# A change to a kernel

A Trainium2 kernel in raw Bass. Each change is traced through the code before it is run; then its result is given, and at the end why.

## The inputs

From the reference program:

~~~python
kernel_name = 'mk_xattn_ffn_d2_seqx_r2_1b20c8'
~~~

The reference program's inputs, by name, type and shape:

~~~text
x: float32 [8, 512, 512]
ctx_1024: float32 [8, 120, 512]
L0_xattn_Wq: float32 [512, 512]
L0_xattn_bq: float32 [512]
L0_xattn_Wk: float32 [512, 512]
L0_xattn_bk: float32 [512]
L0_xattn_Wv: float32 [512, 512]
L0_xattn_bv: float32 [512]
L0_ffn_rhs: float32 [512, 512]
L1_xattn_w_q: float32 [512, 512]
L1_xattn_w_k: float32 [512, 512]
L1_xattn_w_v: float32 [512, 512]
L1_xattn_w_o: float32 [512, 512]
L1_ffn_gate_w: float32 [9, 512]
L1_ffn_dyn_gate_w: float32 [8, 256, 512]
L1_ffn_dyn_up_w: float32 [8, 256, 512]
L1_ffn_dyn_down_w: float32 [8, 512, 256]
L1_ffn_sh_gate_w: float32 [1, 1024, 512]
L1_ffn_sh_up_w: float32 [1, 1024, 512]
L1_ffn_sh_down_w: float32 [1, 512, 1024]
~~~

## The kernel

This version passes the check below. Parts that the changes do not touch are left out, as marked.

~~~python
import concourse.bass as bass
from concourse import mybir
from contextlib import ExitStack
import math
f32 = mybir.dt.float32
f16 = mybir.dt.float16
bf16 = mybir.dt.bfloat16
u32 = mybir.dt.uint32
ALU = mybir.AluOpType
ACT = mybir.ActivationFunctionType
AX = mybir.AxisListType
P = 128
B, S, D = 8, 512, 512
J = 120
T = B * S
NT = T // P
# ... lines 17 to 19 left out
HEADS, DH = 16, 32
HC = P // DH
E = 8
IE, IS = 256, 1024
CAP = 640
# ... lines 25 to 27 left out
CT = CAP // P
# ... lines 29 to 36 left out
def need(eng, sem, n):
    if isinstance(n, int) and n <= 0:
        return
    if isinstance(sem, Again):
        sem, n = sem.handle, sem.reached + n
    eng.wait_ge(sem, n)
class Again:
    def __init__(self, handle, reached):
        self.handle, self.reached = handle, reached
# ... lines 46 to 52 left out
class Scope:
# ... lines 54 to 56 left out
    def sb(self, name, shape, dt=f32):
        return self.ctx.enter_context(self.nc.sbuf_tensor(self.stage + name, shape, dt))
    def ps(self, name, shape, dt=f32):
        return self.ctx.enter_context(self.nc.psum_tensor(self.stage + name, shape, dt))
    def sem(self, name):
        handle = self.nc.alloc_semaphore(self.stage + name)
        Scope.semaphores.append(handle)
        return handle
# ... lines 65 to 72 left out
        last = pe.matmul(out, lhs(a, k), rhs(b, k), start=n == 0, stop=n == len(terms) - 1)
# ... lines 74 to 91 left out
    def before(self, dve, u, read=None):
# ... lines 93 to 112 left out
def front(g, io, m, banks):
    LEAD, LAG = 8, 7
    NH = JB // 2
    KN, QS = HC * KC * J, HC * KC * P // 2
# ... lines 117 to 131 left out
    rsum = m.sb("rsum", [P, 4, 1])
    rinv = m.sb("rinv", [P, 4, 1])
    pT = g.late(8 * D + 2 * J, [P, 2, 2, P], f16)
    lst = m.sb("lst", [P, 4, 6])
# ... lines 136 to 140 left out
    scale = m.sb("scale", [P, 4, 1])
# ... lines 142 to 145 left out
    yq = g.late(7 * D, [P, D])
# ... lines 147 to 179 left out
    ctx_in, bias_in = [m.sem(f"ctx_in{n}") for n in range(2)], m.sem("bias_in")
# ... lines 181 to 185 left out
    b_hi, b_lo, b_prod, col_mm, col_ok, dot_ok, cb_hi, cb_lo = (
        m.sem(n) for n in ("b_hi", "b_lo", "b_prod", "col_mm", "col_ok", "dot_ok", "cb_hi", "cb_lo"))
    m_mm, m_hi, m_lo, b_mm, b_ok = (m.sem(n) for n in ("m_mm", "m_hi", "m_lo", "b_mm", "b_ok"))
    j_mm, j_f, j_hi, j_lo = (m.sem(n) for n in ("j_mm", "j_f", "j_hi", "j_lo"))
    id0, memsets, consts, rounds = m.sem("id0"), m.sem("memsets"), m.sem("consts"), m.sem("rounds")
    r_s1, r_s2, r_q, r_dg, r_mm, r_out, r_bc, r_b = (
        m.sem(n) for n in ("r_s1", "r_s2", "r_q", "r_dg", "r_mm", "r_out", "r_bc", "r_b"))
    k_out = m.sem("k_out")
    id16_ok = m.sem("id16_ok")
    zero_out = m.sem("zero_out")
# ... lines 196 to 209 left out
    def counted(kinds, n):
        return sum(kind in kinds for kind, _ in jobs[:n + 1])
# ... lines 212 to 231 left out
    def sync(sp):
        def half(n):
# ... lines 234 to 259 left out
        weight("L1_wqT")
        sp.wait_ge(memsets, 2)
        for n in range(CAP // P):
# ... lines 263 to 268 stand in the diff
            tiles(3 + n, slice(16 + 4 * n, 20 + 4 * n))
        for h in range(2):
            sp.wait_ge(j_hi, upto("k1", h))
            sp.wait_ge(j_lo, upto("k1", h))
            for b in range(TB * h, TB * h + TB):
                rows = io["k_rows"][b].rearrange("p q (k n) -> p (q k) n", k=KC)
                sp.dma_start(rows, g.k1[:, :, :, b * J:(b + 1) * J].rearrange("p q k n -> p (q k) n")).then_inc(k_out, 16)
        sp.wait_ge(k_out, 16 * B)
        packed_keys(sp, g, io, 0)
    def gpsimd(pool):
        pool.memset(g.ident[:, :], 0.0).then_inc(id0, 1)
        pool.memset(ones, 1.0).then_inc(memsets, 1)
        pool.memset(eps4[:, :], EPS).then_inc(consts, 1)
        pool.memset(half4[:, :], -0.5).then_inc(consts, 1)
        pool.memset(gain4[:, :], SC0 / WS).then_inc(consts, 1)
        pool.memset(g.half[:, :], -0.5).then_inc(consts, 1)
        pool.memset(g.eps[:, :], EPS).then_inc(consts, 1)
        pool.memset(g.one[:, :], 1.0).then_inc(consts, 1)
        pool.memset(g.ws[:, :], WS).then_inc(consts, 1)
        pool.wait_ge(id0, 1)
        pool.affine_select(out=g.ident[:, :], in_=g.ident[:, :], compare_op=ALU.not_equal, fill=1.0,
                           base=0, pattern=[[-1, P]], channel_multiplier=1).then_inc(id0, 1)
        pool.memset(yq[:, :], 0.0).then_inc(memsets, 1)
        pool.wait_ge(consts, 7)
# ... lines 293 to 301 left out
        def first_residual(u):
            if live(u):
                pool.wait_ge(a["y_ok"], u + 1)
                pool.tensor_tensor(g.x[:, u, :], g.x[:, u, :], y[:, u % 2], ALU.add).then_inc(a["x_new"], 1)
        def inverse_root(u):
            if live(u):
# ... lines 308 to 312 left out
                pool.tensor_tensor(lrstd[:, e], lve[:, e], g.half[:, 0:1], ALU.pow).then_inc(q["root"], 1)
        def row_scale(u):
            if live(u):
                e = u % 4
                pool.wait_ge(q["root"], u + 1)
                pool.wait_ge(q["scale"], u + 1)
                need(pool, q["y_ok"], u - 3)
                pool.tensor_tensor(ysc[:, e], scale[:, e], lrstd[:, e], ALU.mult).then_inc(q["ysc"], 1)
        def second_residual(u):
            if live(u):
                pool.wait_ge(q["y_ok"], u + 1)
                pool.tensor_tensor(g.x[:, u, :], g.x[:, u, :], yq[:, :], ALU.add).then_inc(q["x_new"], 1)
# ... lines 325 to 333 left out
    def scalar(act):
# ... lines 335 to 371 left out
        def job_high(n):
            kind, ix = jobs[n]
            rows, cols = shape(kind)
            hi = job_parts(kind, ix)[0]
# ... lines 376 to 461 left out
    def vector(dve):
# ... lines 463 to 493 left out
        def first_keys_low(mm):
            hi, lo = m0_parts(mm, 0)
# ... lines 496 to 535 left out
        def job_low(n):
            kind, ix = jobs[n]
            rows, cols = shape(kind)
            hi, lo = job_parts(kind, ix)
# ... lines 540 to 574 left out
        def maximum(u):
            if live(u):
                dve.wait_ge(a["sim"], u + 1)
                dve.tensor_reduce(nmax[:, u % 4], sim[:, u % 2], AX.X, ALU.max, negate=True).then_inc(a["max"], 1)
# ... lines 579 to 582 left out
        def inverse_sum(u):
            if live(u):
                dve.wait_ge(a["exp"], u + 1)
                need(dve, a["y_ok"], u - 3)
                dve.reciprocal(rinv[:, u % 4], rsum[:, u % 4]).then_inc(a["sum"], 1)
        def second_statistics(u):
            if live(u):
                dve.wait_ge(a["x_new"], u + 1)
                dve.bn_stats(lst[:, u % 4], g.x[:, u, :]).then_inc(q["stats"], 1)
        def second_aggregate(u):
            if live(u):
# ... lines 594 to 596 left out
                dve.bn_aggr(lmv[:, u % 4], lst[:, u % 4]).then_inc(q["aggr"], 1)
        def largest(u):
            if live(u):
                dve.wait_ge(q["xc"], u + 1)
                dve.tensor_reduce(amax[:, u % 4], xc[:, :], AX.X, ALU.max, apply_absolute_value=True).then_inc(q["amax"], 1)
        def row_scale(u):
            if live(u):
                dve.wait_ge(q["amax"], u + 1)
                need(dve, q["ysc"], u - 3)
                dve.tensor_scalar(scale[:, u % 4], amax[:, u % 4], 1e-12 * EPS ** 0.5, -1 / 127.0, ALU.max,
                                  ALU.mult).then_inc(q["scale"], 1)
        def inverse_scale(u):
            if live(u):
                dve.wait_ge(q["scale"], u + 1)
                need(dve, q["xr"], u - 3)
                dve.reciprocal(inv[:, u % 4], scale[:, u % 4]).then_inc(q["inv"], 1)
        def rescaled(u):
            if live(u):
# ... lines 615 to 621 stand in the diff
        def step(t):
            if -8 <= t < -4:
                first_keys_low(t + 8)
            if job_at(t - 1) is not None and jobs[job_at(t - 1)][0] == "v0":
# ... lines 626 to 672 left out
        dve.wait_ge(bias_in, 48)
        dve.tensor_copy(bsp[:, 0], bqk[:, :, :]).then_inc(b_hi, 1)
        dve.tensor_tensor(bprod[:, :], bqk[:, 0, :], bqk[:, 1, :], ALU.mult).then_inc(b_prod, 1)
        dve.wait_ge(b_hi, 1)
# ... lines 677 to 691 left out
    def tensor(pe):
        for half in range(2):
# ... lines 694 to 810 left out
        def outputs(u):
            if live(u):
                b = u // TB
                if u == 0:
                    pe.wait_ge(r_b, 1)
# ... lines 816 to 821 left out
        def integers_transposed(u):
            if live(u):
# ... lines 824 to 827 left out
                if u == 0:
                    pe.wait_ge(id16_ok, 1)
# ... lines 830 to 864 left out
                keys(ring[mm][:, 0:NH], mm, 0, 1).then_inc(m_mm, 1)
            yield from step(t)
        return step_first
# ... lines 868 to 874 stand in the diff
    done.a, done.q, done.j_mm, done.j_hi, done.j_lo, done.jobs = a, q, j_mm, j_hi, j_lo, counted(REAL, NJ - 1)
    return done
def tokens(eng, g, io, b, c, done):
    for i in range(TB):
        src = io["xt_tiles"][b * TB + i, :, :].rearrange("p (a n) -> p a n", n=P)
        eng.dma_start(g.xs[:, c, :, :, i * P:(i + 1) * P].rearrange("p q k n -> p (q k) n"), src).then_inc(done, 16)
def attention1(g, io, m, banks, f):
    LEAD, LAG = 6, 5
    PLACE = (1, 0, 2, 3)
    SM = 7 * D + KC * HC * J
# ... lines 885 to 891 left out
    rsum = g.early(SM + 2 * HEADS, [P, 2, HEADS])
# ... lines 893 to 916 left out
    def sync(sp):
        sp.wait_ge(f.j_mm, f.jobs)
        sp.dma_start(gwf[:, :, :], io["gwT"].rearrange("(k p) n -> p k n", p=P)).then_inc(gw_in, 16)
        def step(t):
            if live(t) and t % TB == 3:
                b = t // TB
                if b + 1 < B:
                    need(sp, c4["s_mm"], KC * TB * b)
                    if b == 0:
                        sp.wait_ge(f.a["exp"], NT)
                        sp.wait_ge(f.q["y_ok"], NT)
# ... lines 928 to 1001 left out
    def vector(dve):
# ... lines 1003 to 1073 left out
        def logits(u):
# ... lines 1075 to 1169 left out
    def tensor(pe):
# ... lines 1171 to 1246 left out
        def product(u, half):
            if not live(u):
                return
            if half == 0:
# ... lines 1251 to 1253 left out
                if u == 0:
                    pe.wait_ge(f.q["y_ok"], NT)
# ... lines 1256 to 1302 left out
    done = State()
    done.steps = range(-LEAD, NT + LAG)
    done.engines = sync, gpsimd, scalar, vector, tensor
    done.xs_in, done.w_lo, done.rows_out, done.gt_out = xs_in, w_lo, rows_out, gt_out
    done.q_mm, done.q_lo, done.xt_mm, done.y_mm, done.of, done.g_tr, done.g_lo, done.l_mm, done.l_ok = (
# ... lines 1308 to 1313 stand in the diff
BIG = 1e30
OFF = float(1 << 20)
class Route:
    def __init__(self, sem, g):
        word = [6 * D + IS // P * D]
        def sb(shape, dt=f32):
            tile = g.land(word[0], shape, dt)
            word[0] += math.prod(shape[1:]) // (2 if dt == bf16 else 1)
            return tile
        A = lambda name: sb([P, NT, E])
        V = lambda name: sb([P, NT, 1])
# ... lines 1325 to 1336 stand in the diff
        tri = sb([P, P], bf16)
# ... lines 1338 to 1376 stand in the diff
                act.activation(ex[:, :, :], diff[:, :, :], ACT.Exp, scale=-1 / WS).then_inc(exp_out.handle, 1)
            if unit == 2 * TOPK:
                for k in range(1, TOPK):
                    need(act, exp_in, TOPK + k)
                    act.activation(pk[k - 1][:, :, :], pk[k - 1][:, :, :], ACT.Exp, scale=1 / WS).then_inc(exp_out.handle, 1)
            if unit == 2 * TOPK + 5:
# ... lines 1383 to 1389 stand in the diff
        def counted_wait(pe):
            need(pe, counted, 1)
        def pieces(dve, bank):
            chained = [0]
            def link(ins):
                chained[0] += 1
                ins.then_inc(done.handle, 1)
                need(dve, done, chained[0])
# ... lines 1398 to 1404 stand in the diff
            link(ts(rev[:, :, :], erow[:, :, :], -1.0, float(E), ALU.mult, ALU.add))
            for k in range(TOPK):
                link(reduce(thr[k][:, :, :], sm[:, :, :], AX.X, ALU.max))
                link(tt(eq[:, :, :], sm[:, :, :], wide(thr[k]), ALU.is_equal))
                link(tt(pr[:, :, :], eq[:, :, :], rev[:, :, :], ALU.mult))
                link(reduce(mx[:, :, :], pr[:, :, :], AX.X, ALU.max))
# ... lines 1411 to 1416 left out
                ts(diff[:, :, :], fac[:, :, :], 0.0, None, ALU.max).then_inc(exp_in.handle, 1)
# ... lines 1418 to 1428 left out
            for k in range(1, TOPK):
                tt(pk[k - 1][:, :, :], thr[k][:, :, :], thr[0][:, :, :], ALU.subtract).then_inc(exp_in.handle, 1)
# ... lines 1431 to 1449 left out
            dve.tensor_copy(selb[:, :, :], sel[:, :, :]).then_inc(sel_ok.handle, 1)
# ... lines 1451 to 1454 left out
            dve.tensor_copy(counts[:, :, :, :], bank).then_inc(counted.handle, 1)
# ... lines 1456 to 1470 left out
            tt(full[:, :, :], full[:, :, :], mx[:, :, 0:1].to_broadcast([P, NT, E + 1]), ALU.subtract).then_inc(exp_in.handle, 1)
            yield
            need(dve, exp_out, 2 * TOPK)
            link(reduce(z[:, :, :], full[:, :, :], AX.X, ALU.add))
            link(reduce(sd[:, :, :], full[:, :, 0:E], AX.X, ALU.add))
            link(dve.reciprocal(z[:, :, :], z[:, :, :]))
            link(ts(z[:, :, :], z[:, :, :], 1 / (WS * HS), None, ALU.mult))
            link(tt(g.gsh[:, :, :], full[:, :, E:E + 1], z[:, :, :], ALU.mult))
            link(tt(sd[:, :, :], sd[:, :, :], z[:, :, :], ALU.mult))
# ... lines 1480 to 1499 stand in the diff
    sp.dma_start(to[:, 0:KC * IE].rearrange("p (k n) -> p k n", k=KC),
                 io["dyn_gT"][e, :, :].rearrange("(k p) n -> p k n", p=P)).then_inc(done.handle, 16)
    sp.dma_start(to[:, KC * IE:2 * KC * IE].rearrange("p (k n) -> p k n", k=KC),
                 io["dyn_uT"][e, :, :].rearrange("(k p) n -> p k n", p=P)).then_inc(done.handle, 16)
    sp.dma_start(to[:, 2 * KC * IE:WN].rearrange("p (k n) -> p k n", k=IE // P),
                 io["dyn_dT"][e, :, :].rearrange("(k p) n -> p k n", p=P)).then_inc(done.handle, 16)
def gather_rows(pool, g, io, e):
    for n in range(CT):
        pool.indirect_dma_start(
            out=g.ex_rows[:, e % 2, n, :], out_offset=None, in_=io["xn_rows"],
            in_offset=bass.IndirectOffsetOnAxis(ap=g.ex_slots[:, e * CT + n, 0:1], axis=0)).then_inc(g.ex_x_in[e % 2].handle, 16)
def shared(g, io, sem, banks, f, t):
    NC = IS // P
    HS2 = S // 2
    SEVEN = 3 * NC
# ... lines 1515 to 1526 left out
    c1, u2, u3, u4 = (g.old(30 * D + n * HS2, [P, HS2]) for n in range(4))
    tok = g.old(20 * D, [P, 2, 2, 4, 2, HS2], f16)
    t_raw, t_new = g.old(16 * D, [P, 2, S]), g.old(18 * D, [P, 4, HS2])
    ps_g, ps_u, ps_y = (banks[0], banks[2]), (banks[1], banks[3]), banks[4:8]
    part = [[b[:, n * HS2:(n + 1) * HS2] for b in banks[0:4]] for n in range(2)]
    s = {n: sem() for n in ("g_mm", "u_mm", "silu", "hf", "h_hi", "h_lo", "d_mm", "y_ok", "warm", "wd_hi", "wd_lo", "kept", "w0_hi", "w0_lo",
# ... lines 1533 to 1542 stand in the diff
        if b <= SEVEN // NC:
            need(eng, s["u_mm"], NC * b)
        else:
            need(eng, s["prod"], 7 * NC * b - 7 * SEVEN)
    def sync(sp):
        def step(b):
            if 0 <= b < B - 1:
# ... lines 1550 to 1555 stand in the diff
                    cs = slice(n * NC // 2, (n + 1) * NC // 2)
                    sp.dma_start(wd_raw[:, cs], down_rows[:, cs]).then_inc(wd_in[n].handle, 16)
                return
            if b >= 1:
                for i in range(TB):
                    need(sp, s["y_ok"], TB * (b - 1) + i + 1)
                    sp.dma_start(io["out"][bass.ds(((b - 1) * TB + i) * P, P), :], res[:, i]).then_inc(out_done.handle, 16)
            if b < B:
# ... lines 1564 to 1566 left out
                need(sp, out_done, 16 * TB * b)
                sp.dma_start(res[:, :, :], io["x_rows"][b * S:(b + 1) * S, :].rearrange("(i p) n -> p i n", p=P)) \
                    .then_inc(s["back"].handle, 16)
            if b == 0:
                for c in range(NC):
# ... lines 1572 to 1577 stand in the diff
        need(sp, t.xt_mm, NT)
        step(-1)
        yield
        for b in range(B + 1):
            step(b)
            yield "rows" if b == B - 1 else None
    def gpsimd(pool):
        need(pool, t.y_mm, NT)
        need(pool, t.o_mm, KC * NT)
        need(pool, t.l_mm, NT)
        need(pool, t.g_tr, NT)
# ... lines 1589 to 1598 stand in the diff
    def scalar(act):
        need(act, t.q_mm, NT)
        need(act, t.w_lo, B)
        act.activation(sg[:, 0, 0:1], g.half[:, 0:1], ACT.Silu).then_inc(s["warm"].handle, 1)
# ... lines 1603 to 1610 left out
        for v in range(SEVEN):
# ... lines 1612 to 1614 left out
            act.activation(sg[:, c % 2], ps_g[c % 2][:, :], ACT.Silu, scale=1 / WS).then_inc(s["silu"].handle, 1)
# ... lines 1616 to 1618 left out
            if v - 1 in SUMS_AT:
                n = SUMS_AT[v - 1]
                need(act, s["sums"], 5 * n + 4)
                act.activation(sums[:, 0, :, :, n * P:(n + 1) * P], s_new[:, :, :, :], ACT.Copy, scale=WS).then_inc(s["sums_hi"].handle, 1)
# ... lines 1623 to 1625 left out
            if b == 0:
# ... lines 1627 to 1629 left out
                act.activation(wd[:, 0, c], wd_raw[:, c], ACT.Copy, scale=WS).then_inc(s["wd_hi"].handle, 1)
            if b == 1 and c == 1:
                need(act, s["d_mm"], NC)
                need(act, s["wd_lo"], NC)
                for i in range(TB):
                    act.activation(kept[:, i], ps_y[i][:, :], ACT.Copy).then_inc(s["kept"].handle, 1)
            yield
        need(act, s["sums"], 5 * NC)
        for v in range(SEVEN, B * NC):
# ... lines 1639 to 1647 left out
            if b == B - 1 and c < 3:
                need(act, g.ex_w_in[0], 48)
                act.activation(g.ex_w0[:, 0, PARTS[c]], g.ex_raw[:, 0, PARTS[c]], ACT.Copy, scale=WS).then_inc(s["w0_hi"].handle, 1)
            need(act, s["mix"], 7 * w + 7)
            need(act, s["hf"], v - 1)
            act.activation(sg[:, c % 2], gate[:, :], ACT.Silu, scale=1 / WS).then_inc(s["silu"].handle, 1)
# ... lines 1654 to 1656 left out
    def vector(dve):
        pieces = routing.pieces(dve, bank)
        tt, stt = dve.tensor_tensor, dve.scalar_tensor_tensor
# ... lines 1660 to 1667 left out
        def token_sums(b):
            d = b % 2
            chained = [14 * (b - 3)]
            def link(ins):
                chained[0] += 1
                ins.then_inc(s["tok_new"].handle, 1)
                need(dve, s["tok_new"], chained[0])
# ... lines 1675 to 1694 left out
            def link(ins):
                nonlocal made
                made += 1
                ins.then_inc(s["sums"].handle, 1)
                need(dve, s["sums"], made)
# ... lines 1700 to 1718 left out
        for v in range(SEVEN):
# ... lines 1720 to 1724 left out
            stt(hf[:, c % 2], ps_u[c % 2][:, :], HS / WS, sg[:, c % 2], ALU.mult, ALU.mult).then_inc(s["hf"].handle, 1)
            yield
            low(v)
            if b == 0:
                need(dve, s["wd_hi"], c + 1)
                stt(wd[:, 1, c], wd_raw[:, c], WS, wd[:, 0, c], ALU.mult, ALU.subtract).then_inc(s["wd_lo"].handle, 1)
            if v == 2 * NC - 1:
                need(dve, s["kept"], TB)
                need(dve, s["back"], 16)
                for i in range(TB):
                    stt(res[:, i], kept[:, i], gsh[:, i, :], res[:, i], ALU.mult, ALU.add).then_inc(s["y_ok"].handle, 1)
# ... lines 1736 to 1750 left out
        for v in range(SEVEN, B * NC):
# ... lines 1752 to 1756 left out
            tt(u2[:, :], part[0][1], c1[:, :], ALU.add).then_inc(s["mix"].handle, 1)
            need(dve, s["prod"], 7 * w + 3)
            need(dve, s["mix"], 7 * w + 1)
            tt(u3[:, :], part[0][2], u2[:, :], ALU.add).then_inc(s["mix"].handle, 1)
# ... lines 1761 to 1763 left out
            tt(u4[:, :], part[0][3], u2[:, :], ALU.add).then_inc(s["mix"].handle, 1)
            need(dve, s["mix"], 7 * w + 2)
            need(dve, s["hf"], v)
            tt(up[:, HS2:S], part[0][3], u3[:, :], ALU.add).then_inc(s["mix"].handle, 1)
            ahead(b, c)
            if b == B - 1 and c < 3:
                need(dve, s["w0_hi"], c + 1)
                stt(g.ex_w0[:, 1, PARTS[c]], g.ex_raw[:, 0, PARTS[c]], WS, g.ex_w0[:, 0, PARTS[c]],
# ... lines 1772 to 1777 stand in the diff
            need(dve, s["prod"], 7 * w + 6)
            tt(up[:, 0:HS2], part[1][2], u3[:, :], ALU.add).then_inc(s["mix"].handle, 1)
            need(dve, s["prod"], 7 * w + 7)
            need(dve, s["mix"], 7 * w + 3)
            tt(gate[:, HS2:S], part[1][3], u4[:, :], ALU.add).then_inc(s["mix"].handle, 1)
# ... lines 1783 to 1787 left out
            stt(hf[:, c % 2], up[:, :], HS / WS, sg[:, c % 2], ALU.mult, ALU.mult).then_inc(s["hf"].handle, 1)
# ... lines 1789 to 1794 left out
    def tensor(pe):
# ... lines 1796 to 1819 left out
        for v in range(SEVEN):
# ... lines 1821 to 1835 left out
            if v == BORROW:
                routing.counted_wait(pe)
# ... lines 1838 to 1848 left out
        for v in range(SEVEN, B * NC):
# ... lines 1850 to 1861 left out
            else:
                need(pe, s["mix"], 7 * w - 2)
            product(part[0][0], lambda a, k: g.wgu[:, k, a, cs], lambda q, k: xT[:, d, q, k, left])
            if w == 0:
                need(pe, s["hf"], v - 1)
            else:
                need(pe, s["mix"], 7 * w - 6)
            product(part[0][1], lambda a, k: sums[:, a, 1, k, cs], lambda q, k: tok[:, d, q, 1, k, :])
            if w == 0:
                need(pe, s["silu"], v)
            else:
                need(pe, s["mix"], 7 * w - 1)
            product(part[0][2], lambda a, k: sums[:, a, 2, k, cs], lambda q, k: tok[:, d, q, 2, k, :])
            if w == 0:
                need(pe, s["hf"], v)
# ... lines 1877 to 1882 stand in the diff
            need(pe, s["mix"], 7 * w + 2)
            product(part[1][2], lambda a, k: g.wgu[:, KC + 2 + k, a, cs], lambda q, k: tok[:, d, q, 3, k, :])
            need(pe, s["mix"], 7 * w + 4)
            product(part[1][3], lambda a, k: sums[:, a, 3, k, cs], lambda q, k: xT[:, d, q, 2 + k, right])
        for v in range(B * NC - 2, B * NC):
# ... lines 1888 to 1890 left out
    done = State()
    done.engines = sync, gpsimd, scalar, vector, tensor
    done.w0_hi, done.w0_lo, done.mix, done.y_ok = (s[n] for n in ("w0_hi", "w0_lo", "mix", "y_ok"))
    done.mixed = done.all_products = 7 * (B * NC - SEVEN)
    done.products = s["prod"]
    return done
def experts(g, io, sem, banks, f):
    TURNED = 2
    PARTED = slice(0, TURNED * P), slice(TURNED * P, CAP)
# ... lines 1900 to 1902 left out
    raw, xg, res, lst = g.ex_raw, g.ex_rows, g.ex_res, g.ex_slots
# ... lines 1904 to 1920 left out
    def slot(u, n):
# ... lines 1922 to 1926 left out
    def sync(sp):
        def rows_turned(u, c, n):
# ... lines 1929 to 1933 left out
            sp.dma_start_transpose(xT[:, c, :, :, n * P:(n + 1) * P].rearrange("p q k n -> p (q k) n"),
                                   halves[:, slot(u, n)].rearrange("p q n -> p (q n)")).then_inc(turned.handle, 16)
# ... lines 1936 to 1954 left out
    def gpsimd(pool):
        def step(e, d):
# ... lines 1957 to 1961 left out
            if ok(u):
                c = (d + 1) % 2
                need(pool, s["added"], 16 * CT * u)
                for n in range(CT):
                    need(pool, s["y_ok"], CT * u + n + 1)
                    pool.indirect_dma_start(
                        out=io["out"], out_offset=bass.IndirectOffsetOnAxis(ap=lst[:, u * CT + n, 0:1], axis=0),
                        in_=res[:, c, n, :], in_offset=None, compute_op=ALU.add).then_inc(s["added"].handle, 16)
# ... lines 1970 to 1976 left out
    def scalar(act):
        def silu(u, n):
# ... lines 1979 to 1982 left out
            act.activation(sg[:, n % 2, cols], ps_g[n % 2][:, cols], ACT.Silu, scale=1 / WS).then_inc(s["silu"].handle, 1)
# ... lines 1984 to 1989 left out
        def rows_high(u, c, n):
            if n >= TURNED:
                need(act, x_in[c], 16 * CT * (u // 2 + 1))
                slot_free(act, u, n)
                act.activation(halves[:, slot(u, n), 0], xg[:, c, n], ACT.Copy).then_inc(s["xt_hi"].handle, 1)
# ... lines 1995 to 1998 left out
            act.activation(xT[:, c, 0, :, n * P:(n + 1) * P], ps_x[n % 2][:, :, :], ACT.Copy).then_inc(s["xt_hi"].handle, 1)
        def output(u, c, i):
            need(act, s["y_mm"], CT * u + i + 1)
# ... lines 2002 to 2008 stand in the diff
                need(act, s["u_mm"], 4 * (u - 1))
            if n == 2:
                need(act, s["y_mm"], CT * (u - 1))
            act.activation(w[c][:, 0, PARTS[n]], raw[:, c, PARTS[n]], ACT.Copy, scale=WS).then_inc(s["w_hi"].handle, 1)
# ... lines 2013 to 2040 left out
    def vector(dve):
        def unit(u, d, n):
            v = 4 * u + n
            h, i = UNITS[n]
            cols, wide = PARTED[h], slice(0, width(h))
# ... lines 2046 to 2158 left out
def stages(nc, g, io):
    with ExitStack() as ctx:
        banks = [Scope(nc, ctx, "bank").ps(f"{n}", [P, D]) for n in range(8)]
        first = front(g, io, Scope(nc, ctx, "front"), banks)
        free = list(first.again)
        def sem():
            return Again(*free.pop())
# ... lines 2166 to 2176 stand in the diff
        def both(eng, n, join, after):
            begin = first.engines[n](eng)
            step, finish = second.engines[n](eng)
            behind = [(s, part) for s in second.steps for part in range(2)]
# ... lines 2181 to 2222 left out
def program(nc, io, out):
    Scope.semaphores = []
    with ExitStack() as ctx:
# ... lines 2226 to 2229 left out
        g.half = m.sb("half", [P, 1])
# ... lines 2231 to 2234 left out
        g.logits = m.sb("logits", [P, NT, E + 1])
# ... lines 2236 to 2239 left out
        half = g.wgu[:, 0:KC].rearrange("p k q n -> p (k q n)"), g.wgu[:, KC:2 * KC].rearrange("p k q n -> p (k q n)")
        g.m0 = half[0][:, 0:2 * KC * JB].rearrange("p (q k n) -> p q k n", q=2, k=KC)
        g.v0 = half[1][:, 0:2 * B * D].rearrange("p (q b n) -> p q b n", q=2, b=B)
        g.x_in = [m.sem(f"x_in{n}") for n in range(7)]
        g.keys_in = [m.sem(f"keys_in{n}") for n in range(2)]
        io = dict(io, out=out)
        io["xn_rows"] = nc.dram_tensor("xn_rows", [T + CAP, D], f32, kind="Internal").ap()
        io["x_rows"] = nc.dram_tensor("x_rows", [T, D], f32, kind="Internal").ap()
# ... lines 2248 to 2254 stand in the diff
            EARLY, LATE = KC * JB + KC * D, 9 * D
            land = a.sb("land", [P, 18 * D + KN + QN + EARLY + LATE])
            def view(region):
                def at(word, shape, dt=f32):
                    wide = dt in (f32, u32, mybir.dt.int32)
                    words = math.prod(shape[1:]) if wide else math.prod(shape[1:]) // 2
                    flat = region[:, word:word + words]
                    flat = flat if dt == f32 else flat.bitcast(dt)
# ... lines 2263 to 2280 left out
            g.queries = g.place[:, KN:KN + QN].bitcast(f16).rearrange("p (s r n) -> p s r n", s=2, r=HC)
            g.simb, g.rs = g.place[:, KN:KN + JB], g.place[:, 2 * D:3 * D]
            g.early, g.late = view(early), view(late)
            g.old = view(g.x[:, :, :].rearrange("p t n -> p (t n)"))
            g.ex_raw, g.ex_rows = g.land(6 * D, [P, 2, WN]), g.land(18 * D, [P, 2, CT, D])
# ... lines 2286 to 2291 stand in the diff
    import numpy as np
    c = np.ascontiguousarray
    def chunks(v):
        return c(v.reshape(KC, P).T)
# ... lines 2296 to 2315 left out
    io = {name: nc.dram_tensor("in_" + name, v.shape, mybir.dt.from_np(v.dtype), kind="ExternalInput").ap()
          for name, v in arrays.items()}
# ... lines 2318 to 2321 left out
~~~

## The check

Each version is built for the chip and then run in the instruction-level simulator with its race detector on. The run must end, and the outputs must be finite and agree with the reference within bounds. A version can fail by a data race, a semaphore race, a deadlock, NaN or inf, wrong values, a read of memory that it has not written, or a refusal by the build. The simulator fills memory that was never written with NaN and refuses most reads of bytes that still belong to an earlier tile.

## Change 1, to the kernel above

~~~diff
--- before.py
+++ after.py
@@ -263,6 +263,8 @@
             rows = slice(T + n * P, T + (n + 1) * P)
             sp.dma_start(io["xn_rows"][rows, :], yq).then_inc(zero_out, 16)
             sp.dma_start(io["out"][rows, :], yq).then_inc(zero_out, 16)
+        sp.dma_start(io["row_weights"][T * E:, :].rearrange("(p n) c -> p (n c)", p=P),
+                     yq[:, 0:CAP * E // P]).then_inc(zero_out, 16)
         for n, name in enumerate(("L1_wvT", "L1_wkT", "L1_wqT", "L1_woT")):
             sp.wait_ge(w_lo, splits_to(name))
             sp.wait_ge(w_hi, splits_to(name))
@@ -615,7 +617,7 @@
                 dve.wait_ge(q["y_mm"], u + 1)
                 dve.wait_ge(q["ysc"], u + 1)
                 if u == 0:
-                    dve.wait_ge(zero_out, 32 * (CAP // P))
+                    dve.wait_ge(zero_out, 32 * (CAP // P) + 16)
                 need(dve, q["x_new"], u)
                 dve.scalar_tensor_tensor(yq[:, :], ps_qy[:, :], ysc[:, u % 4], g.rs[:, :], ALU.mult,
                                          ALU.mult).then_inc(q["y_ok"], 1)
@@ -868,7 +870,8 @@
     done = State()
     done.steps = range(-LEAD, NT + LAG + 1)
     done.engines = sync, gpsimd, scalar, vector, tensor
-    done.again = [(x, 1) for x in (r_s2, r_bc, r_b, b_hi, b_lo, b_prod, col_mm, dot_ok, id16_ok)]
+    done.again = [(id0, 2), (consts, 7), (j_f, B), (bias_in, 48), (k_out, 16 * B), (zero_out, 16 * (2 * CT + 1))]
+    done.again += [(x, 1) for x in (r_s2, r_bc, r_b, b_hi, b_lo, b_prod, col_mm, dot_ok, id16_ok)]
     done.again += [(x, 2) for x in (r_s1, memsets, col_ok, row_sum, row_nb, b_mm, b_ok, ctx_hi, ctx_lo, rounds)]
     done.again += [(x, KC) for x in (r_q, r_dg, r_mm, r_out, cb_hi, cb_lo, row_c, wx_hi, wx_lo, g_mm, g_hi, g_lo, m_mm, m_hi, m_lo)]
     done.again += [(x, 16) for x in (*half_in, *loaded.values(), rhs_in, *ctx_in, *x_in)]
@@ -1308,6 +1311,14 @@
         s[n] for n in ("q_mm", "q_lo", "xt_mm", "y_mm", "of", "g_tr", "g_lo", "l_mm", "l_ok"))
     done.s_mm, done.exp, done.p_lo, done.o_mm = (c4[n] for n in ("s_mm", "exp", "p_lo", "o_mm"))
     return done
+LO = 32
+HI = CAP // LO
+EQ = P // LO
+WHOLE = 1.5 * 2.0 ** 23
+CONSTS = 9
+def high_of(m):
+    h, n = divmod(m, CT)
+    return n * (P // LO) + h
 TOPK = 4
 TOP_P = 0.75
 JITTER2 = 0.2
@@ -1325,12 +1336,12 @@
         sm, alive, absl, rev, eq, pr, diff, fac, ex, keep = (
             A(n) for n in ("sm", "alive", "absl", "rev", "eq", "pr", "diff", "fac", "ex", "keep"))
         oh = [A(f"oh{k}") for k in range(TOPK)]
-        rw, sel, pos, kept, wgt, slot = (A(n) for n in ("rw", "sel", "pos", "kept", "wgt", "slot"))
+        rw, sel, pos, kept, wgt = (A(n) for n in ("rw", "sel", "pos", "kept", "wgt"))
         cum0, cum1 = sm, absl
         thr = [V(f"thr{k}") for k in range(TOPK)]
         mult = [V(f"mult{k}") for k in range(TOPK)]
-        mx, athr, z, z8, csum, valid, rsum, sd, sk = (
-            V(n) for n in ("mx", "athr", "z", "z8", "csum", "valid", "rsum", "sd", "sk"))
+        mx, athr, z, z8, csum, valid, rsum, sd = (
+            V(n) for n in ("mx", "athr", "z", "z8", "csum", "valid", "rsum", "sd"))
         pk = [V(f"pk{k}") for k in range(1, TOPK)]
         full = sb([P, NT, E + 1])
         selb = sb([P, NT, E], bf16)
@@ -1338,39 +1349,83 @@
         one = sb([P, P], bf16)
         erow = sb([P, NT, E], mybir.dt.int32)
         token = sb([P, NT, 1], mybir.dt.int32)
-        blank = g.ex_slots.bitcast(mybir.dt.int32)
-        load = sb([P, NT, TOPK, 2], u32)
-        index = sb([P, NT, TOPK], u32)
+        empty = sb([P, 2, EQ, HI], mybir.dt.int32)
+        weight_at = sb([P, 2, EQ, HI], mybir.dt.int32)
+        name = sb([P, NT, 1])
+        PAIR = 2 * EQ * HI
+        absent, place, named, found = (g.land(6 * D + n * PAIR, [P, 2, EQ, HI]) for n in range(4))
+        entry = g.land(6 * D + 4 * PAIR, [P, 2 * EQ, HI, 2], u32).rearrange("p (a k) m c -> p a k m c", a=2)
+        hi, hi1, lo1 = oh[0], oh[1], oh[2]
+        row_of = g.land(6 * D, [P, NT, E * HI], f16)
+        col_of = g.land(11 * D, [P, NT, E * LO], f16)
         counts = g.land(g.ends - WN, [P, 2, NT, E])
         done = sem()
-        consts, exp_in, exp_out, sel_ok, count_mm, counted, lists = (
-            sem() for n in range(7))
-        blank_out, listed = g.soft[0], g.soft[1]
+        consts, exp_in, exp_out, sel_ok, count_mm, counted, placed, rowed, marked, list_mm, entries, weights_out, moved = (
+            sem() for n in range(13))
+        fetched = g.soft
         wide = lambda v: v[:, :, 0:1].to_broadcast([P, NT, E])
-        def constants(pool, io):
+        def constants(pool):
             pool.iota(erow[:, :, :], pattern=[[0, NT], [1, E]], base=0, channel_multiplier=0).then_inc(consts.handle, 1)
-            pool.iota(token[:, :, :], pattern=[[P, NT], [0, 1]], base=0, channel_multiplier=1).then_inc(consts.handle, 1)
-            pool.iota(blank[:, :, 0:1].rearrange("p (e n) c -> p e n c", e=E),
-                      pattern=[[0, E], [P, CAP // P], [0, 1]], base=T, channel_multiplier=1).then_inc(consts.handle, 1)
-            pool.memset(blank[:, :, 1:2], 0).then_inc(consts.handle, 1)
+            for half in range(2):
+                pool.iota(token[:, half * NT // 2:(half + 1) * NT // 2, :], pattern=[[P, NT // 2], [0, 1]],
+                          base=1 if half else -T // 2, channel_multiplier=1).then_inc(consts.handle, 1)
+                pool.iota(empty[:, half], pattern=[[-LO, EQ], [P, HI // CT], [LO * HI // CT, CT]],
+                          base=T - T // 2, channel_multiplier=1).then_inc(consts.handle, 1)
+                pool.iota(weight_at[:, half], pattern=[[1, EQ], [0, HI]], base=half * EQ + E * T // 2,
+                          channel_multiplier=0).then_inc(consts.handle, 1)
             pool.memset(one[:, :], 1.0).then_inc(consts.handle, 1)
-            need(pool, consts, 5)
+            need(pool, consts, CONSTS - 1)
             pool.affine_select(out=tri[:, :], in_=one[:, :], compare_op=ALU.is_ge, fill=0.0, base=0,
                                pattern=[[1, P]], channel_multiplier=-1).then_inc(consts.handle, 1)
-            need(pool, consts, 6)
-            pool.dma_start(io["lists"].rearrange("(n p) c -> p n c", p=P), blank[:, :, :].bitcast(u32)).then_inc(blank_out.handle, 16)
-            need(pool, blank_out, 16)
-        def scatter(pool, io):
-            need(pool, lists, 1)
-            for n in range(NT * TOPK):
-                t, k = divmod(n, TOPK)
-                need(pool, listed[n % 2], 16 * (n // 2))
+            need(pool, consts, CONSTS)
+        def marks(pool):
+            need(pool, placed, 1)
+            for j in range(LO):
+                pool.tensor_scalar(col_of.rearrange("p t (e j) -> p t e j", j=LO)[:, :, :, j], lo1[:, :, :], float(j + 1), None,
+                                   ALU.is_equal).then_inc(marked.handle, 1)
+        def list_products(pe, out):
+            need(pe, marked, LO)
+            need(pe, rowed, HI)
+            for half in range(2):
+                for t in range(NT):
+                    last = pe.matmul(out[:, half], col_of[:, t, half * EQ * LO:(half + 1) * EQ * LO],
+                                     row_of[:, t, half * EQ * HI:(half + 1) * EQ * HI], start=t == 0, stop=t == NT - 1)
+            last.then_inc(list_mm.handle, 1)
+        def list_entries(dve, out):
+            chained = [0]
+            def link(ins):
+                chained[0] += 1
+                ins.then_inc(entries.handle, 1)
+                need(dve, entries, chained[0])
+            flat = lambda v: v[:, :, :, :].rearrange("p a k m -> p a (k m)")
+            need(dve, list_mm, 1)
+            link(dve.tensor_copy(flat(found), out))
+            link(dve.tensor_scalar(absent[:, :, :, :], found[:, :, :, :], 0.0, None, ALU.is_equal))
+            link(dve.tensor_copy(named[:, :, :, :], empty[:, :, :, :]))
+            link(dve.scalar_tensor_tensor(place[:, :, :, :], found[:, :, :, :], 0.0, found[:, :, :, :], ALU.is_gt, ALU.subtract))
+            link(dve.tensor_tensor(absent[:, :, :, :], absent[:, :, :, :], named[:, :, :, :], ALU.mult))
+            link(dve.tensor_copy(named[:, :, :, :], weight_at[:, :, :, :]))
+            link(dve.tensor_tensor(place[:, :, :, :], absent[:, :, :, :], place[:, :, :, :], ALU.subtract))
+            link(dve.tensor_scalar(entry[:, :, :, :, 0], place[:, :, :, :], float(T // 2), None, ALU.add))
+            link(dve.scalar_tensor_tensor(entry[:, :, :, :, 1], place[:, :, :, :], float(E), named[:, :, :, :], ALU.mult, ALU.add))
+        def move(sp, io):
+            need(sp, placed, 1)
+            sp.dma_start(io["row_weights"][0:T * E, :].rearrange("(t p e) c -> p t (e c)", p=P, e=E), wgt[:, :, :]) \
+                .then_inc(weights_out.handle, 16)
+            need(sp, entries, 9)
+            to = g.ex_slots.rearrange("p (a e n) c -> p a e (n c)", a=2, e=EQ)
+            for h in range(HI // CT):
+                for k in range(EQ):
+                    sp.dma_start(to[h * LO:(h + 1) * LO, :, k, :],
+                                 entry[k * LO:(k + 1) * LO, :, k, h * CT:(h + 1) * CT, :].rearrange("p a n c -> p a (n c)")) \
+                        .then_inc(moved.handle, 16)
+        def fetch_weights(pool, io):
+            need(pool, moved, self.moves)
+            need(pool, weights_out, 16)
+            for n in range(E * CT):
                 pool.indirect_dma_start(
-                    out=io["lists"], out_offset=bass.IndirectOffsetOnAxis(ap=index[:, t, k:k + 1], axis=0),
-                    in_=load[:, t, k, :], in_offset=None, bounds_check=E * CAP - 1, oob_is_err=False) \
-                    .then_inc(listed[n % 2].handle, 16)
-            for turn in listed:
-                need(pool, turn, 16 * NT * TOPK // 2)
+                    out=g.ex_weights[:, n:n + 1], out_offset=None, in_=io["row_weights"],
+                    in_offset=bass.IndirectOffsetOnAxis(ap=g.ex_slots[:, n, 1:2], axis=0)).then_inc(fetched.handle, 16)
         def exponentials(act, unit):
             if unit % 2 == 1 and unit < 2 * TOPK:
                 need(act, exp_in, unit // 2 + 1)
@@ -1383,7 +1438,7 @@
                 need(act, exp_in, 2 * TOPK)
                 act.activation(full[:, :, :], full[:, :, :], ACT.Exp, scale=1 / WS).then_inc(exp_out.handle, 1)
         def count(pe, bank):
-            need(pe, consts, 6)
+            need(pe, consts, CONSTS)
             need(pe, sel_ok, 1)
             pe.matmul(bank[:, 0], tri[:, :], selb[:, :, :], start=True, stop=True)
             pe.matmul(bank[:, 1], one[:, :], selb[:, :, :], start=True, stop=True).then_inc(count_mm.handle, 1)
@@ -1398,7 +1453,8 @@
             lg = g.logits[:, :, 0:E]
             tt, ts, stt = dve.tensor_tensor, dve.tensor_scalar, dve.scalar_tensor_tensor
             reduce = dve.tensor_reduce
-            need(dve, consts, 6)
+            need(dve, consts, CONSTS)
+            link(dve.tensor_copy(name[:, :, :], token[:, :, :]))
             link(dve.memset(alive[:, :, :], 1.0))
             link(dve.tensor_copy(sm[:, :, :], lg))
             link(stt(absl[:, :, :], lg, -1.0, lg, ALU.mult, ALU.max))
@@ -1480,20 +1536,22 @@
             link(tt(wgt[:, :, :], rw[:, :, :], wide(sd), ALU.mult))
             link(tt(wgt[:, :, :], wgt[:, :, :], kept[:, :, :], ALU.mult))
             yield
-            link(stt(slot[:, :, :], erow[:, :, :], float(CAP), pos[:, :, :], ALU.mult, ALU.add))
-            link(ts(slot[:, :, :], slot[:, :, :], -1.0 - OFF, None, ALU.add))
-            link(tt(slot[:, :, :], slot[:, :, :], kept[:, :, :], ALU.mult))
-            for k in range(TOPK):
-                yield
-                link(tt(eq[:, :, :], oh[k][:, :, :], slot[:, :, :], ALU.mult))
-                link(reduce(sk[:, :, :], eq[:, :, :], AX.X, ALU.add))
-                link(ts(index[:, :, k:k + 1], sk[:, :, :], OFF, None, ALU.add))
-                link(tt(eq[:, :, :], oh[k][:, :, :], wgt[:, :, :], ALU.mult))
-                link(reduce(load[:, :, k, 1:2].bitcast(f32), eq[:, :, :], AX.X, ALU.add))
-                link(dve.tensor_copy(load[:, :, k, 0:1], token[:, :, :]))
-            dve.tensor_copy(sk[:, :, :], sk[:, :, :]).then_inc(lists.handle, 1)
-            yield
-        self.constants, self.scatter, self.exponentials = constants, scatter, exponentials
+            link(ts(hi[:, :, :], pos[:, :, :], 1.0 / LO, -(LO + 1) / (2.0 * LO), ALU.mult, ALU.add))
+            link(ts(hi[:, :, :], hi[:, :, :], WHOLE, None, ALU.add))
+            link(ts(hi[:, :, :], hi[:, :, :], WHOLE, None, ALU.subtract))
+            link(stt(lo1[:, :, :], hi[:, :, :], -float(LO), pos[:, :, :], ALU.mult, ALU.add))
+            stt(hi1[:, :, :], hi[:, :, :], 1.0, kept[:, :, :], ALU.add, ALU.mult).then_inc(placed.handle, 1)
+            yield
+            need(dve, placed, 1)
+            for m in range(HI):
+                stt(row_of.rearrange("p t (e m) -> p t e m", m=HI)[:, :, :, m], hi1[:, :, :], float(high_of(m) + 1),
+                    wide(name), ALU.is_equal, ALU.mult).then_inc(rowed.handle, 1)
+                if m % CT == CT - 1:
+                    yield
+        assert word[0] <= 28 * D, word[0]
+        self.constants, self.marks, self.exponentials = constants, marks, exponentials
+        self.moved, self.moves = moved, 16 * EQ * HI // CT
+        self.list_products, self.list_entries, self.move, self.fetch_weights = list_products, list_entries, move, fetch_weights
         self.count, self.counted_wait, self.pieces = count, counted_wait, pieces
 def expert_weights(sp, g, io, e, c):
     to, done = g.ex_raw[:, c], g.ex_w_in[c]
@@ -1533,10 +1591,12 @@
                             "prod", "c1", "mix", "tok_new", "tok_hi", "sums", "sums_hi", "raw_in", "back")}
     wd_in = [sem() for n in range(2)]
     x_in = [sem() for n in range(2)]
-    out_done, slots_in = g.out_done, g.soft[2]
+    out_done = g.out_done
     routing = Route(sem, g)
     SHIFT = 1
     BORROW = NC + 4 + SHIFT
+    LISTS_AT = SEVEN + 2
+    list_bank = banks[1][:, HS2:HS2 + 2 * EQ * HI].rearrange("p (a n) -> p a n", a=2)
     bank = ps_u[SHIFT % 2][:, :].rearrange("p (a t e) -> p a t e", a=2, e=E)
     kept = wd_raw[:, 0:TB]
     def products_done(eng, b):
@@ -1550,6 +1610,8 @@
                 c = (b + 1) % 2
                 products_done(sp, b)
                 tokens(sp, g, io, b + 1, c, x_in[c].handle)
+            if b == LISTS_AT // NC + 2:
+                routing.move(sp, io)
             if b == -1:
                 down_rows = io["sh_dT"].rearrange("(c p) n -> p c n", p=P)
                 for n in range(2):
@@ -1572,6 +1634,7 @@
                     sp.dma_start(s_raw[c], io["sh_guT"][:, c * P:(c + 1) * P].rearrange("(k p) n -> p k n", p=P)) \
                         .then_inc(s["raw_in"].handle, 16)
             if b == B - 2:
+                need(sp, routing.moved, routing.moves)
                 for e in range(2):
                     expert_weights(sp, g, io, e, e)
         need(sp, t.s_mm, KC * NT)
@@ -1589,10 +1652,9 @@
         for n in range(2):
             need(pool, t.rows_out[n], 8 * NT)
             need(pool, t.gt_out[n], 8 * NT)
-        routing.constants(pool, io)
-        routing.scatter(pool, io)
-        pool.dma_start(g.ex_slots[:, :, :], io["lists"].rearrange("(n p) c -> p n c", p=P)).then_inc(slots_in.handle, 16)
-        need(pool, slots_in, 16)
+        routing.constants(pool)
+        routing.marks(pool)
+        routing.fetch_weights(pool, io)
         for e in range(2):
             gather_rows(pool, g, io, e)
         yield
@@ -1772,6 +1834,8 @@
                     ALU.mult, ALU.subtract).then_inc(s["w0_lo"].handle, 1)
             if c == 1:
                 rows(b - 1, range(2))
+            if v == LISTS_AT:
+                routing.list_entries(dve, list_bank)
             need(dve, s["prod"], 7 * w + 5)
             need(dve, s["silu"], v)
             tt(gate[:, 0:HS2], part[1][0], c1[:, :], ALU.add).then_inc(s["mix"].handle, 1)
@@ -1877,6 +1941,8 @@
             else:
                 need(pe, s["mix"], 7 * w)
             product(part[0][3], lambda a, k: sums[:, a, 0, k, cs], lambda q, k: tok[:, d, q, 0, k, :])
+            if v == LISTS_AT:
+                routing.list_products(pe, list_bank)
             down(v - 2)
             need(pe, s["c1"], w + 1)
             product(part[1][0], lambda a, k: g.wgu[:, 2 + k, a, cs], lambda q, k: xT[:, d, q, 2 + k, left])
@@ -2002,7 +2068,7 @@
             if i == 0:
                 need(act, s["added"], 16 * CT * (u - 1))
             act.activation(res[:, c, i], ps_y[i % 2][:, :], ACT.Copy,
-                           scale=lst[:, u * CT + i, 1:2].bitcast(f32)).then_inc(s["y_ok"].handle, 1)
+                           scale=g.ex_weights[:, u * CT + i:u * CT + i + 1]).then_inc(s["y_ok"].handle, 1)
         def weights_high(u, c, n):
             need(act, w_in[c], 48 * (u // 2 + 1))
             if n == 0:
@@ -2166,11 +2232,11 @@
         g.x_out = sem()
         second = attention1(g, io, Scope(nc, ctx, "attention1"), banks, first)
         spare = Scope(nc, ctx, "moe")
-        chain = spare.sem("lists_and_added")
+        chain = spare.sem("weights_and_added")
         turns = [spare.sem(f"turn{n}") for n in range(2)]
-        g.soft = Again(chain, 0), [Again(turn, 0) for turn in turns], Again(chain, 16)
-        g.ex_x_in = [Again(turn, 16 * NT * TOPK // 2) for turn in turns]
-        g.ex_added = Again(chain, 16 + 16)
+        g.soft = Again(chain, 0)
+        g.ex_x_in = [Again(turn, 0) for turn in turns]
+        g.ex_added = Again(chain, 16 * E * CT)
         g.out_done, g.ex_w_in = sem(), [sem() for n in range(2)]
         third = shared(g, io, sem, banks, first, second)
         fourth = experts(g, io, sem, banks, third)
@@ -2248,7 +2314,7 @@
         io["xt_tiles"] = nc.dram_tensor("xt_tiles", [NT, P, 2 * KC * P], f16, kind="Internal").ap()
         io["q_rows"] = nc.dram_tensor("q_rows", [NT, P, 2, KC * P], f16, kind="Internal").ap()
         io["k_rows"] = nc.dram_tensor("k_rows", [B, P, 2, KC * J], f16, kind="Internal").ap()
-        io["lists"] = nc.dram_tensor("lists", [E * CAP, 2], u32, kind="Internal").ap()
+        io["row_weights"] = nc.dram_tensor("row_weights", [(T + CAP) * E, 1], f32, kind="Internal").ap()
         with ExitStack() as actx:
             a = Scope(nc, actx, "att")
             KN, QN = HC * KC * J, HC * KC * P
@@ -2286,6 +2352,7 @@
             g.ex_res = g.old(21 * D, [P, 2, CT, D])
             g.ex_w0 = g.land(ends - WN, [P, 2, WN], f16)
             g.ex_slots = g.land(ends - WN - E * CT * 2, [P, E * CT, 2], u32)
+            g.ex_weights = g.logits.rearrange("p t e -> p (t e)")[:, 0:E * CT]
             g.gsh = g.land(ends - WN - E * CT * 2 - NT, [P, NT, 1])
             stages(nc, g, io)
 def layout(a):
~~~

### Trace

Step 1, the hunks in order.
- front sync: one more DMA zeroes row_weights[T*E:] from yq, on zero_out.
- DVE wait on zero_out goes 160 to 176.
- done.again gains six recycled semaphores.
- New constants LO=32, HI=20, EQ=4, high_of.
- Route drops slot, sk, load and index. It adds empty, weight_at, name, overlays at 6*D and 11*D, 13 semaphores, marks, list_products, list_entries, move and fetch_weights.
- count and pieces wait on CONSTS=9; the tail of pieces is rewritten.
- shared: list_bank in banks[1], LISTS_AT=26, a move on SP, a moved wait before expert_weights.
- gpsimd: constants, marks, fetch_weights, gathers.
- DVE and PE hooks at v=26.
- experts: scale comes from g.ex_weights.
- chain, turns, ex_added are rebased; row_weights replaces lists; ex_weights lies on logits.

Step 2, zero fill. row_weights[T*E:] has 640*8 = 5120 rows, viewed as [128, 40]; the source is yq[:, 0:40]. Increments are 5*2*16 + 16 = 176, the new wait and the recycled value 16*(2*5+1). `sp.wait_ge(memsets, 2)` precedes it. Closed.

Step 3, recycled counts. id0: memset plus affine_select, 2. consts: seven memsets. k_out: 8*16. bias_in is waited at 48. The increments of j_f are left out, so its value 8 cannot be judged.

Step 4, Route space. Words start at 14D = 7168. There are 19 A tiles of 256 (4864) and 19 V tiles of 32 (608); then full 288, selb 128, tri and one 128, erow 256, token 32, empty and weight_at 320, name 32. The sum is 6656, end 13824 = 27D, under the assert's 28D.

Step 5, overlays. row_of is 32*160/2 = 2560 words, 6D to 11D. col_of is 32*256/2 = 4096 words, 11D to 19D, so it covers sm..keep (14D to 19D). Pool writes it after `need(pool, placed, 1)`, and placed follows the linked chain; oh[0] starts at 19D. The scratch and entry (960 words at 6D) overwrite row_of only after list_mm. expert_weights waits on moved, which follows entries and so list_mm. ex_rows (18D to 28D) is gathered after moved and weights_out, which cover wgt, empty and weight_at. No overlap is left open in printed lines.

Step 6, arithmetic. hi = round((pos-16.5)/32): pos 1 gives 0, 32 gives 0, 33 gives 1. lo1 is 1..32. Names are -2048..-1 and 1..2048, exact in f16. A found v>0 gives place v-1, a negative v gives v; adding 2048 gives 0..4095. The weight index is place*8 + e + 16384, which is token*8 + e. Correct for filled slots.

Step 7, are empty slots right? move puts entry column h*5+n at partition 32h+lo, column n: list position 128n+32h+lo. The empty iota is `[[-LO, EQ], [P, HI // CT], [LO * HI // CT, CT]]`, which steps h by 128 and n by 128. At h=3, n=4, lo=31 it gives 2048+31+384+512, row 5023. xn_rows has 4736 rows and row_weights 37888; 5023*8 is past both. An absent slot at position 639 therefore makes fetch_weights and gather_rows run out of bounds. This needs an expert holding fewer than 640 tokens; with 4096 tokens and up to four choices each, all eight may be full. A real fault, but dependent on the data.

Step 8, list_bank. banks[1][:, 256:416] is the right half of bank 1. Seven products use part[0][0..3] and part[1][0], [2], [3], so part[1][1] is unused and the columns are free. Is the bank free of readers when PE writes it? At v=26, w=2, PE issues part[0][0], part[0][1] (bank 1), part[0][2], part[0][3], then `routing.list_products(pe, list_bank)`. Its waits are `need(pe, marked, LO)` and `need(pe, rowed, HI)`. DVE in the same round runs `tt(u2[:, :], part[0][1], c1[:, :], ALU.add)`, a read of bank 1 across all partitions, mix 7w+1 = 15. PE has so far waited on mix 12, 8, 13 and 14 at most, none from this round. The neighbouring second writes do wait: part[1][0] on c1 w+1, part[1][2] on mix 7w+2, part[1][3] on mix 7w+4. list_products has no wait for mix 15.

Step 9, could rowed supply that order? Only if DVE issues the last row_of piece after u2 of v=26. The lines that advance pieces are left out. rowed comes from the last yields of pieces, and list_entries at v=26 takes them as done. If they end before u2, nothing orders u2's read against the list matmuls. The Trainium skill's PSUM page says two engines on one bank and quadrant collide even at disjoint columns, and that the hardware does not arbitrate.

Step 10, afterwards. list_entries copies bank 1 before mix 19 is issued on DVE; PE at v=27 waits `7 * w - 2` = 19 before its first product, and part[0][1] follows. Ordered. The start flag at list_products clears only bits, and part[0][1] has ended its group. No deadlock: list_mm needs only mix 14 and earlier.

Step 11, move. 4*4 DMAs of 16 make 256 = moves. SP issues it at b=5; entries needs 9 links, and nine are written. Fine.

Step 12, ex_weights. Forty fetches raise fetched (chain) to 640. Who waits for it? fetch_weights ends without a wait, and gather_rows follows on the same queue. ACT's output reads ex_weights after y_mm and `need(act, s["added"], 16 * CT * (u - 1))`: -80 for u=0 and 0 for u=1, and `need` returns for n <= 0. Pool's `16 * CT * u` is 0 at u=0. The first real wait, 640+80, is at u=1 on Pool and u=2 on ACT. Before, `need(pool, slots_in, 16)` stood ahead of the gathers, so the x_in waits carried the order.

Step 13, does x_in still carry it? The gathers are issued after the fetches, but the skill's DMA page states that two DMAs through one engine or queue are not ordered in completion. But by that page all 16 engines post the +1 of a gpsimd DMA, each after its earlier writes, so a full x_in count covers the fetches too. So for u=0 and u=1 ACT's scale read follows the fetch writes to ex_weights through these x_in counts; changed lines add no wait on `fetched`, and the unchanged left-out lines had no such semaphore value to wait on except through ex_added.

Step 14, weighing. The bank 1 overlap holds unless rowed comes late; the bad empty rows need an unfilled expert. The first of these is a missing order between accesses. The forecast is a data race. What could still let it pass is late row pieces together with full experts.

Verdict before the run: it fails with a data race (chance of passing: 30 in 100).

### Result

The version failed with a data race.

~~~text
PsumBankConflict: PSUM bank conflict (core 0): DVE READ(bank_1) and the earlier PE WRITE(bank_1) both use PSUM bank 1, partitions 0-31, and nothing orders them: the earlier instruction is PE instruction #7573 and engine DVE is only synchronized with PE instructions through #7551.
Prior Instruction I-20502 :  PE Matmult out=[dt.float32@bank_1_set+256:[[512, 128], [1, 80]]] in=[dt.float16@att_land_set+7584:[[47360, 128], [1, 80]], dt.float16@att_land_set+13568:[[47360, 128], [1, 128]]] start_tensor_calc=False stop_tensor_calc=False tile_size=(128, 128) tile_position=(0, 0) 
Current Instruction I-9616 : DVE TensorTensor wait:S[front_m_hi]>=18 out=[dt.float32@program_x_set+15616:[[16384, 128], [1, 256]]] in=[dt.float32@bank_1_set:[[512, 128], [1, 256]], dt.float32@program_x_set+15360:[[16384, 128], [1, 256]]] op=AluOpType.add  update:S[front_m_hi]++1
~~~

## Trying a fix

Step 8: the DVE read at bank_1 is the `u2` add; PE #7573 at `bank_1_set+256` belongs to `list_products`. PE must wait for mix `7 * w + 1`. Step 7 names a further fault, mended too: the `empty` rows; a wait on `fetched`, which steps 12 and 13 ask about, is added as well.

~~~diff
--- before.py
+++ after.py
@@ -1370,5 +1370,5 @@
                 pool.iota(token[:, half * NT // 2:(half + 1) * NT // 2, :], pattern=[[P, NT // 2], [0, 1]],
                           base=1 if half else -T // 2, channel_multiplier=1).then_inc(consts.handle, 1)
-                pool.iota(empty[:, half], pattern=[[-LO, EQ], [P, HI // CT], [LO * HI // CT, CT]],
+                pool.iota(empty[:, half], pattern=[[-LO, EQ], [LO, HI // CT], [LO * HI // CT, CT]],
                           base=T - T // 2, channel_multiplier=1).then_inc(consts.handle, 1)
                 pool.iota(weight_at[:, half], pattern=[[1, EQ], [0, HI]], base=half * EQ + E * T // 2,
@@ -1427,4 +1427,5 @@
                     out=g.ex_weights[:, n:n + 1], out_offset=None, in_=io["row_weights"],
                     in_offset=bass.IndirectOffsetOnAxis(ap=g.ex_slots[:, n, 1:2], axis=0)).then_inc(fetched.handle, 16)
+            need(pool, fetched, 16 * E * CT)
         def exponentials(act, unit):
             if unit % 2 == 1 and unit < 2 * TOPK:
@@ -1943,4 +1944,5 @@
             product(part[0][3], lambda a, k: sums[:, a, 0, k, cs], lambda q, k: tok[:, d, q, 0, k, :])
             if v == LISTS_AT:
+                need(pe, s["mix"], 7 * w + 1)
                 routing.list_products(pe, list_bank)
             down(v - 2)
~~~

At v=26 the wait is for mix 15, which needs only products PE has already issued, so no cycle arises. Pool waits for 40 fetches, 640, before the gathers and before `ex_added` counts on. The last empty row becomes 4096+31+96+512 = 4735, inside 4736. The remaining risk is an overlap with a left-out reader or a semaphore reused too early, which the first message hid. Chance of passing: 77 in 100.

The patched version passed the check.

The run confirms that no reported fault is left; the patched version was not run on a chip. The mix wait cures the bank 1 fault, holding the list matmuls until `u2` has read. The printed lines do not show that mix 15 "needs only products PE has already issued": `u2` also adds `c1`, made in left-out lines. That no cycle arises is shown by the run, which ended. The `fetched` wait gives up overlap of fetches with gathers. It and the `empty` hunk were not tested alone, so no run shows that the check needed either.

## Why change 1 failed

The rule is in the message and in the Trainium skill's PSUM page: two engines on one bank and quadrant need an order, whatever the columns.

Before the change PE next wrote bank 1 only after `need(pe, s["mix"], 7 * w - 6)`, 15 at w=3, so the `u2` add of w=2 had read it.

By that page a chip is harmed too whenever the two overlap: `PSUM_COLLISION` and wrong data read.

The trace in hindsight. The forecast was right, and steps 8 and 9 decided it, with the right instruction pair. The result settles step 9's doubt: the row pieces supplied no order.

Step 1 is false in "13 semaphores" as an addition: thirteen is the new total, seven are new and `lists` goes. Step 10 is false in "list_mm needs only mix 14 and earlier": it also needs marked 32 and rowed 20.

Step 7's fault is real: 4096+31+384+512 = 5023 exceeds 4735. The patched version's `[LO, HI // CT]` gives 128n+32h, 4735 at most. Whether the inputs reach an empty entry was not shown.

Steps 12 and 13 rest partly on left-out lines. The patched version waits for all 640 counts of `fetched` before the gathers, which gives the order they ask for.

To carry over. When a change puts a new matmul into unused columns of a PSUM bank, check every other engine's access to that bank and quadrant for an order, since disjoint columns do not separate them.
